# A change to a kernel

A Trainium2 kernel in Tile for eight cores. Each change is traced through the code before it is run; then its result is given, and at the end why.

## The inputs

From the reference program:

~~~python
kernel_name = 'mk_decoder_postln_d1_seqx_r4_80c8ec'
~~~

The reference program's inputs, by name, type and shape, before any split over the cores:

~~~text
x: bfloat16 [2, 512, 1024]
ctx_4096: bfloat16 [2, 1024, 1024]
L0_attn_Wq: bfloat16 [1024, 32, 32]
L0_attn_bq: bfloat16 [32, 32]
L0_attn_Wk: bfloat16 [1024, 32, 8]
L0_attn_bk: bfloat16 [32, 8]
L0_attn_Wv: bfloat16 [1024, 32, 8]
L0_attn_bv: bfloat16 [32, 8]
L0_xattn_x1_scale: bfloat16 [1]
L0_xattn_x1_zp: bfloat16 [1]
L0_xattn_x2_scale: bfloat16 [1]
L0_xattn_x2_zp: bfloat16 [1]
L0_ffn_gate_w: bfloat16 [1024, 8]
L0_ffn_up_w: bfloat16 [1024, 2048]
L0_ffn_down_w: bfloat16 [2048, 1024]
L0_ffn_fc1_w: bfloat16 [1024, 512]
L0_ffn_fc2_w: bfloat16 [512, 1024]
L0_ffn_expert_w: bfloat16 [512, 512]
L0_ffn_ln_gamma: bfloat16 [1024]
L0_ffn_ln_beta: bfloat16 [1024]
~~~

## The kernel

This version passes the check below.

~~~python
import concourse.bass as bass
import concourse.tile as tile
from concourse import mybir
from concourse.libnrt import PhysicalAddress, get_dma_mask_from_physical, logical_to_physical_core_id
from concourse.masks import make_identity
BF = mybir.dt.bfloat16
F32 = mybir.dt.float32
F16 = mybir.dt.float16
ACT = mybir.ActivationFunctionType
ALU = mybir.AluOpType
AX = mybir.AxisListType
EPS = 1e-5
QD = (64, 64, 128)
def input_shard_spec():
    return {
        "x": ("core_a", ("core_b", "hbm"), None),
        "ctx_4096": ("core_a", ("core_b", "hbm"), None),
        "L0_attn_Wq": (("core_b", "hbm"), None, None),
    }
def chip(arm):
    rank = arm.logical % 8
    phys = [logical_to_physical_core_id(arm.logical - rank + r, arm.node_id_4, trn_type="TRN2") for r in range(8)]
    return rank, arm.pa.phys, phys
def send(cc, arm, dst, src, sem, done):
    rank, me, phys = chip(arm)
    mask = get_dma_mask_from_physical(me, me)
    dsts = [bass.Dst(dst, write_sem=sem.sem)]
    for r in (rank ^ 2, rank ^ 3, rank ^ 1):
        pa = PhysicalAddress.from_phys(phys[r])
        assert get_dma_mask_from_physical(me, phys[r]) == mask
        dsts.append(bass.Dst(dst, rid=pa.rid, pnc=pa.pnc, write_sem=sem.sem))
    cc.remote_dma_fused([bass.RemoteDMATransfer(dma_engine_mask=mask, srcs=[src], dsts=dsts)], local_sem=done)
    return bin(mask).count("1")
def kernel(tc: tile.TileContext, ins: dict, outs: list) -> None:
    nc = tc.nc
    pid = nc.partition_id()
    with (
        nc.allow_low_precision("bf16 activations"),
        tc.sbuf_pool(name="w", bufs=1) as wp,
        tc.sbuf_pool(name="p", bufs=2) as pp,
        tc.psum_pool(name="ps", bufs=1) as ps,
    ):
        gath = wp.tile([128, 8, 2, 512], BF, name="gath")
        wqs = [wp.tile([128, 8, n], BF, name="wqs%d" % i) for i, n in enumerate(QD)]
        c16 = [wp.tile([128, 4, 1026], F16, name="c16_%d" % i) for i in range(2)]
        order = (1, 2, 3, 4, 5, 6, 7)
        halves = {1: (7, 8), 2: (0, 1), 3: (2, 3)}
        o_d = outs[0].rearrange("b s n -> (b s) n")
        with tc.collective(replica_groups=[list(range(8))], shared_outs=[gath[:]] + [t[:] for t in wqs + c16], sems=16) as cc:
            with tc.manual_schedule():
                fin = body(tc, nc, cc, ins, wp, pp, ps, wqs, c16)
            for arm in tc.SwitchCoreId([mybir.EngineType.Pool], n=256):
                rank, me, phys = chip(arm)
                cc.wait_inc(cc.sems[9], 16, block_collective=True)
                def put(to, slot, src, sem):
                    pa = PhysicalAddress.from_phys(phys[to])
                    mask = get_dma_mask_from_physical(me, phys[to])
                    cc.remote_dma(slot, src, remote_sem=cc.sems[sem], pid=pa.pnc, routing_id=pa.rid, dma_engine_mask=mask)
                def got(frm, slot, sem):
                    n = bin(get_dma_mask_from_physical(phys[frm], me)).count("1")
                    cc.wait_inc(cc.sems[sem], n, acquire=[slot])
                whole = {4: 4, 5: 5, 6: 15, 7: 6}
                if rank == 0:
                    for r in order:
                        if r in halves:
                            for h in (1, 0):
                                got(r, gath[:, r, h, :], halves[r][1 - h])
                        else:
                            got(5 if r == 7 else r, gath[:, r, :, :], whole[r])
                elif rank in halves:
                    for h in (1, 0):
                        put(0, gath[:, rank, h, :], fin[:, h], halves[rank][1 - h])
                elif rank == 7:
                    put(5, gath[:, 7, :, :], fin, 6)
                else:
                    put(0, gath[:, rank, :, :], fin, whole[rank])
                    if rank == 5:
                        got(7, gath[:, 7, :, :], 6)
                        put(0, gath[:, 7, :, :], gath[:, 7, :, :], 6)
        o_h = o_d.rearrange("t (h n) -> t h n", h=2)
        with tc.If(pid == 0):
            for r, n, h in ((0, 1, 1), (0, 1, 0), (1, 1, 1), (1, 1, 0), (2, 2, 1), (4, 1, None), (2, 1, 0), (5, 1, None), (3, 1, 0), (6, 1, None), (7, 1, None)):
                to = o_h[128 * r:128 * r + 128 * n].rearrange("(r p) h n -> p r h n", p=128)
                src = gath[:, r:r + n] if r else fin.rearrange("p (r h) n -> p r h n", r=1)
                if h is not None:
                    to, src = to[:, :, h, :], src[:, :, h, :]
                nc.sync.dma_start(out=to, in_=src)
def body(tc, nc, cc, ins, wp, pp, ps, wqs, c16):
    pe, dve, act, pool, sp = nc.tensor, nc.vector, nc.scalar, nc.gpsimd, nc.sync
    def W(shape, dt, name):
        return wp.tile(shape, dt, name=name)
    def small(n, name, dt=F32):
        return wp.tile([128, n], dt, name=name)
    def bank(tag, shape=(128, 512), dt=F32, name=None):
        return ps.tile(list(shape), dt, name=name or "ps_" + tag, tag=tag, bufs={"A": 2, "S": 2, "M": 2}.get(tag, 1))
    xs = W([128, 1024], BF, "xs")
    wq = W([128, 2, 1024], BF, "wq")
    wq_mine = [W([128, 2, n], BF, "wq_mine%d" % i) for i, n in enumerate(QD)]
    wk = W([128, 8, 256], BF, "wk")
    wv = W([128, 8, 256], BF, "wv")
    cx = W([128, 2, 1024], BF, "cx")
    cq = W([128, 2, 1026], F16, "cq")
    fc1 = W([128, 8, 512], BF, "fc1")
    gate = W([128, 8, 8], BF, "gate")
    up = W([128, 8, 2048], BF, "up")
    ew = W([128, 4, 512], BF, "ew")
    down = W([128, 16, 1024], BF, "down")
    fc2 = W([128, 4, 1024], BF, "fc2")
    rows = W([128, 1536], BF, "rows")
    sc = W([128, 4], BF, "sc")
    warm = W([128, 128], BF, "warm")
    ident = W([128, 128], BF, "ident")
    make_identity(nc, ident[:])
    dve.memset(warm[:], 0.0)
    row0 = W([128, 128], BF, "row0")
    dve.memset(row0[:], 0.0)
    dve.memset(row0[0:1, :], 1.0)
    dve.memset(rows[:, 0:1536], 0.0)
    ident16 = W([128, 128], F16, "ident16")
    ones = W([128, 128], BF, "ones")
    pool.memset(ones[:], 1.0)
    eps = W([128, 1], F32, "eps")
    dve.memset(eps[:], EPS)
    dve.tensor_copy(ident16[:], ident[:])
    act.preload_act_table_set("natural_log_exp_and_others")
    for i, n in enumerate(("L0_xattn_x1_scale", "L0_xattn_x1_zp", "L0_xattn_x2_scale", "L0_xattn_x2_zp")):
        (act if i < 2 else pool).dma_start(out=sc[:, i:i + 1], in_=ins[n][:].partition_broadcast(128))
    def row(name, at, n):
        src = ins[name]
        src = src.rearrange("(o d) h -> o (d h)", o=1) if len(src.shape) == 2 else src.rearrange("(o n) -> o n", o=1)
        sp.dma_start(out=rows[0:1, at:at + n], in_=src)
    kt = lambda w: w.rearrange("(k p) n -> p k n", p=128)
    kv = lambda w: w.rearrange("(k p) d g -> p k (d g)", p=128)
    for i in range(2):
        sp.dma_start(out=wq[:, i, :], in_=kv(ins["L0_attn_Wq"])[:, i, :])
    sp.dma_start(out=xs[:], in_=ins["x"][0])
    for i in range(2):
        sp.dma_start(out=wk[:, 4 * i:4 * i + 4, :], in_=kv(ins["L0_attn_Wk"])[:, 4 * i:4 * i + 4, :])
    row("L0_attn_bk", 1024, 256)
    row("L0_attn_bq", 0, 1024)
    junk = bank("A", name="junk")
    for _ in range(20):
        pe.matmul(junk[:, 0:128], lhsT=warm[:], rhs=warm[:], start=True, stop=True)
    wq4 = [wq[:, i, :].rearrange("p (c r) -> p c r", r=4) for i in range(2)]
    wsum = [bank("S", (128, 2, 64), name="wsum"), bank("S", (128, 192), name="wsum")]
    for i in range(2):
        for r in range(4):
            pe.matmul(wsum[0][:, i, :], lhsT=ident[:], rhs=wq4[i][:, 0:64, r], start=(r == 0), stop=(r == 3))
        if i == 0:
            for _ in range(5):
                pe.matmul(junk[:, 0:128], lhsT=warm[:], rhs=warm[:], start=True, stop=True)
    act.copy(wq_mine[0][:], wsum[0][:])
    for r in range(4):
        pe.matmul(wsum[1][:], lhsT=ident[:], rhs=wq4[1][:, 64:256, r], start=(r == 0), stop=(r == 3))
    for i, c in ((1, 0), (2, 64)):
        n = QD[i]
        act.copy(wq_mine[i][:, 1, :], wsum[1][:, c:c + n])
        dve.tensor_reduce(wq_mine[i][:, 0, :], wq4[0][:, 64 + c:64 + c + n, :], axis=AX.X, op=ALU.add)
    dve.tensor_copy(wv[0:1, 0, 0:1], wq_mine[1][0:1, 1, 0:1])
    for arm in tc.SwitchCoreId([mybir.EngineType.Pool], n=256):
        rank = arm.logical % 8
        for i in range(3):
            slot = wqs[i][:, 2 * (rank % 4):2 * (rank % 4) + 2, :]
            n = send(cc, arm, slot, wq_mine[i][:], cc.sems[12 + i], cc.sems[9])
            cc.wait_inc(cc.sems[9], n, acquire_for_writing=[wq_mine[i][:]])
    for i in range(3):
        cc.wait_inc(cc.sems[12 + i], 64, acquire=[wqs[i][:]])
    def filler(n, tile_):
        for _ in range(n):
            pe.matmul(tile_, lhsT=warm[:], rhs=warm[:], start=True, stop=True)
    def transposed(src, dt, idn, name, evac):
        t = W([128, 8, 128], dt, "t_" + name)
        for h in range(2):
            tp = bank("TV"[h], (128, 4, 128), dt, "tp_" + name)
            for k in range(4):
                pe.transpose(tp[:, k, :], src[:, 512 * h + 128 * k:512 * h + 128 * k + 128], idn[:])
            evac(h, t[:, 4 * h:4 * h + 4, :], tp[:])
        return t
    def copy2(h, o, i):
        if h == 0:
            dve.tensor_copy(o, i)
        else:
            act.copy(o, i)
    xT = transposed(xs, BF, ident, "x", copy2)
    xr = small(256, "xr")
    xs4 = xs[:].rearrange("p (c r) -> p c r", r=4)
    dve.tensor_reduce(xr[:, 0:128], xs4[:, 0:128, :], axis=AX.X, op=ALU.add)
    pool.tensor_tensor(out=xr[:, 128:256], in0=xs4[:, 128:256, 0], in1=xs4[:, 128:256, 1], op=ALU.add)
    for r in (2, 3):
        pool.tensor_tensor(out=xr[:, 128:256], in0=xr[:, 128:256], in1=xs4[:, 128:256, r], op=ALU.add)
    scf = small(4, "scf")
    dve.tensor_copy(scf[:], sc[:])
    rs = small(4, "rs")
    dve.reciprocal(rs[:], scf[:])
    offs = small(4, "offs")
    dve.tensor_scalar(out=offs[:], in0=scf[:], scalar1=1024.0, scalar2=None, op0=ALU.add)
    noff = small(1, "noff")
    act.activation(noff[:], offs[:, 1:2], ACT.Copy, scale=-1.0)
    noff2 = small(1, "noff2")
    act.activation(noff2[:], offs[:, 3:4], ACT.Copy, scale=-1.0)
    lnrs = small(1, "lnrs")
    act.activation(lnrs[:], rs[:, 0:1], ACT.Ln)
    sp.dma_start(out=wv[:], in_=kv(ins["L0_attn_Wv"]))
    row("L0_attn_bv", 1280, 256)
    sp.dma_start(out=cx[:], in_=kt(ins["ctx_4096"][0]))
    sp.dma_start(out=fc1[:], in_=kt(ins["L0_ffn_fc1_w"]))
    sp.dma_start(out=gate[:], in_=kt(ins["L0_ffn_gate_w"]))
    up_d = kt(ins["L0_ffn_up_w"])
    k_sb = W([128, 32, 8], BF, "k_sb")
    q_sb = W([128, 32, 8], BF, "q_sb")
    v_sb = W([128, 8, 32], BF, "v_sb")
    bq4 = rows[:, 0:1024].rearrange("p (c r) -> p r c", r=4)
    def kv_proj(w, b, tag):
        t = bank(tag, (128, 256), name="kv_ps")
        for k in range(8):
            pe.matmul(t[:], lhsT=xT[:, k, :], rhs=w[:, k, :], start=(k == 0), stop=False)
        pe.matmul(t[:], lhsT=row0[:], rhs=rows[:, b:b + 256], start=False, stop=True)
        return t
    filler(4, junk[:, 0:128])
    t = kv_proj(wk, 1024, "M")
    dve.tensor_copy(k_sb[:].rearrange("p e g -> p (e g)"), t[:])
    q_ps = [bank("A", (128, 64), name="q_ps"), bank("S", (128, 64), name="q_ps"), bank("S", (128, 128), name="q_ps")]
    parts = [slice(0, 64), slice(64, 128), slice(128, 256)]
    for i in range(3):
        for r in range(4):
            pe.matmul(q_ps[i][:], lhsT=row0[:], rhs=bq4[:, r, parts[i]], start=(r == 0), stop=False)
        for k in range(8):
            pe.matmul(q_ps[i][:], lhsT=xT[:, k, :], rhs=wqs[i][:, k, :], start=False, stop=(k == 7))
        act.copy(q_sb[:].rearrange("p d g -> p (d g)")[:, parts[i]], q_ps[i][:])
    s1 = small(5, "s1")
    s2 = small(5, "s2")
    sq = wk[:, 0:4, :].rearrange("p a b -> p (a b)")
    act.activation(sq, xs[:], ACT.Copy, scale=1 / 1024.0, accum_out=s1[:, 0:1])
    act.activation(sq, xs[:], ACT.Square, scale=1 / 32.0, accum_out=s2[:, 0:1])
    y1 = [bank("M", name="y1") for _ in range(2)]
    for h in range(2):
        pe.matmul(y1[h][:], lhsT=ident[:], rhs=xs[:, 512 * h:512 * h + 512], start=True, stop=True)
    DV = GV = 6
    p1s, ss, p2s, avs = {}, {}, {}, {}
    def P1(q, dv=DV):
        p1s[q] = p1 = pp.tile([128, 8, 32, 8], BF, name="p1", tag="p1", bufs=3)
        for eng, lo, hi in ((dve, 0, dv), (pool, dv, 8)):
            n = hi - lo
            eng.tensor_tensor(
                out=p1[:, lo:hi],
                in0=q_sb[:, 8 * q + lo:8 * q + hi, None, :].broadcast_to([128, n, 32, 8]),
                in1=k_sb[:, None, :, :].broadcast_to([128, n, 32, 8]),
                op=ALU.mult,
            )
    def S(q, mid=None):
        ss[q] = s = bank("S", (128, 8, 32), name="s")
        for g in range(8):
            if g == 4 and mid:
                mid()
            pe.matmul(s[:].rearrange("p d e -> p (d e)"), lhsT=ident[:], rhs=p1s[q][:, :, :, g].rearrange("p d e -> p (d e)"), start=(g == 0), stop=(g == 7))
    nms = {}
    def NM(q):
        nms[q] = nm = pp.tile([128, 8], BF, name="nm", tag="nm")
        dve.tensor_reduce(nm[:], ss[q][:], axis=AX.X, op=ALU.max, negate=True)
    def MX(q):
        s = ss[q]
        pe.matmul(s[:], lhsT=ident[:], rhs=nms[q][:, :, None].broadcast_to([128, 8, 32]), start=False, stop=True, skip_group_check=True)
    def EX(q):
        p2s[q] = p2 = pp.tile([128, 9, 8, 32], BF, name="p2", tag="p2", bufs=3)
        act.activation(p2[:, 8], ss[q][:], ACT.Exp, scale=float(1.0 / 32 ** 0.5))
    def P2(q, parts=1):
        p2 = p2s[q]
        w = 32 // parts
        for c in range(parts):
            es = slice(w * c, w * c + w)
            for eng, lo, hi in ((pool, GV, 8), (dve, 0, GV)):
                n = hi - lo
                eng.tensor_tensor(
                    out=p2[:, lo:hi, :, es],
                    in0=p2[:, 8:9, :, es].broadcast_to([128, n, 8, w]),
                    in1=v_sb[:, lo:hi, None, es].broadcast_to([128, n, 8, w]),
                    op=ALU.mult,
                )
    def AV(q, mid=None, at=12):
        avs[q] = av = bank("VT"[q % 2], (128, 8, 9), name="av")
        for e in range(32):
            if e == at and mid:
                mid()
            pe.matmul(av[:], lhsT=ident[:], rhs=p2s[q][:, :, :, e].rearrange("p g d -> p d g"), start=(e == 0), stop=(e == 31))
    ats = {}
    sa = small(4, "sa")
    def AT1(q):
        av = avs[q]
        rc = pp.tile([128, 8], F32, name="rc", tag="rc")
        dve.reciprocal(rc[:], av[:, :, 8])
        ats[q] = at = pp.tile([128, 8, 8], BF, name="at", tag="at")
        dve.scalar_tensor_tensor(
            out=at[:], in0=av[:, :, 0:8], scalar=1.0, in1=rc[:, :, None].broadcast_to([128, 8, 8]),
            op0=ALU.mult, op1=ALU.mult, accum_out=sa[:, q:q + 1],
        )
    def MO(q):
        at = ats[q]
        atf = at[:].rearrange("p d g -> p (d g)")
        wt = pp.tile([128, 64], F32, name="wt", tag="wt")
        dve.scalar_tensor_tensor(out=wt[:], in0=xr[:, 64 * q:64 * q + 64], scalar=0.5, in1=atf, op0=ALU.mult, op1=ALU.add)
        dve.scalar_tensor_tensor(out=s1[:, q + 1:q + 2], in0=sa[:, q:q + 1], scalar=4 / 1024.0, in1=s1[:, q:q + 1], op0=ALU.mult, op1=ALU.add)
        wj = pp.tile([128, 64], F32, name="wj", tag="wj")
        dve.tensor_tensor_reduce(
            out=wj[:], in0=atf, in1=wt[:], scale=4 / 1024.0, scalar=s2[:, q:q + 1],
            op0=ALU.mult, op1=ALU.add, accum_out=s2[:, q + 1:q + 2],
        )
    def AT2(q):
        at = ats[q]
        h, c = q // 2, 256 * (q % 2)
        pe.matmul(
            y1[h][:, c:c + 256], lhsT=ident[:],
            rhs=at[:].rearrange("p d g -> p (d g)")[:, :, None].broadcast_to([128, 64, 4]),
            start=False, stop=True, skip_group_check=True,
        )
    csum = small(2, "csum")
    def CC(k):
        dve.tensor_scalar(out=cx[:, k, :], in0=cx[:, k, :], scalar1=lo[:], scalar2=hi[:], op0=ALU.max, op1=ALU.min)
    def CA(k):
        act.activation(cq[:, k, 0:1024], cx[:, k, :], ACT.Identity, bias=offs[:, 3:4], scale=rs[:, 2:3], accum_out=csum[:, k:k + 1])
        act.activation(cq[:, k, 1024:1025], csum[:, k:k + 1], ACT.Identity, bias=noff2[:], scale=1.0 / 1024)
    def CS(k, then):
        for arm in tc.SwitchCoreId([mybir.EngineType.Pool], n=256):
            n = send(cc, arm, c16[k][:, arm.logical % 4, :], cq[:, k, :], cc.sems[10 + k], cc.sems[9])
            then()
            if k == 0:
                cc.wait_inc(cc.sems[9], n, acquire_for_writing=[cq[:, k, :]])
        cc.wait_inc(cc.sems[10 + k], 64, acquire=[c16[k][:]])
    def mx(q):
        if q not in nms:
            NM(q)
        MX(q)
        EX(q)
    P1(0, 7)
    lo = small(1, "lo")
    dve.scalar_tensor_tensor(out=lo[:], in0=scf[:, 3:4], scalar=-1.0, in1=scf[:, 2:3], op0=ALU.mult, op1=ALU.mult)
    hi = small(1, "hi")
    dve.scalar_tensor_tensor(out=hi[:], in0=scf[:, 2:3], scalar=255.0, in1=lo[:], op0=ALU.mult, op1=ALU.add)
    P1(1)
    S(0)
    P1(2)
    t = kv_proj(wv, 1280, "A")
    act.copy(v_sb[:], t[:].rearrange("p (e g) -> p g e", g=8))
    mx(0)
    CC(0)
    CC(1)
    dve.memset(cq[:, :, 1025:1026], 1.0)
    S(1)
    P2(0)
    CA(0)
    CS(0, lambda: pool.memset(up[0:1, 0, 0:1], 0.0))
    sp.dma_start(out=up[:, :, 0:512], in_=up_d[:, :, 0:512])
    S(2, mid=lambda: mx(1))
    P1(3)
    NM(2)
    AV(0)
    P2(1)
    CA(1)
    mx(2)
    AT1(0)
    S(3)
    CS(1, lambda: pool.memset(up[0:1, 0, 512:513], 0.0))
    for c in range(1, 4):
        sp.dma_start(out=up[:, :, 512 * c:512 * c + 512], in_=up_d[:, :, 512 * c:512 * c + 512])
    gam = W([128, 1024], BF, "gam")
    bet = W([128, 1024], BF, "bet")
    sp.dma_start(out=bet[:], in_=ins["L0_ffn_ln_beta"][:].partition_broadcast(128))
    sp.dma_start(out=gam[:], in_=ins["L0_ffn_ln_gamma"][:].partition_broadcast(128))
    sp.dma_start(out=ew[:], in_=kt(ins["L0_ffn_expert_w"]))
    sp.dma_start(out=fc2[:], in_=kt(ins["L0_ffn_fc2_w"]))
    dn_d = kt(ins["L0_ffn_down_w"])
    for h in range(2):
        for c in range(2):
            sp.dma_start(out=down[:, 8 * c:8 * c + 8, 512 * h:512 * h + 512], in_=dn_d[:, 8 * c:8 * c + 8, 512 * h:512 * h + 512])
    P2(2)
    AV(1, mid=lambda: mx(3), at=26)
    AT2(0)
    s12 = small(1, "s12")
    dve.tensor_tensor(out=s12[:], in0=scf[:, 0:1], in1=scf[:, 2:3], op=ALU.mult)
    ns12 = small(1, "ns12")
    dve.tensor_scalar(out=ns12[:], in0=s12[:], scalar1=-1.0, scalar2=None, op0=ALU.mult)
    MO(0)
    ns12z = small(1, "ns12z")
    dve.tensor_tensor(out=ns12z[:], in0=ns12[:], in1=offs[:, 3:4], op=ALU.mult)
    AT1(1)
    P2(3)
    AV(2, mid=lambda: AT2(1), at=20)
    y01 = W([128, 512], F32, "y01")
    act.copy(y01[:], y1[0][:])
    AT1(2)
    MO(1)
    MO(2)
    AV(3, mid=lambda: AT2(2), at=26)
    AT1(3)
    MO(3)
    AT2(3)
    junk = bank("A", name="junk2")
    filler(26, junk[:, 0:128])
    def ln_rstd(var, bias, name):
        l = small(1, name + "_l")
        act.activation(l[:], var, ACT.Ln, bias=bias)
        r = small(1, name + "_r")
        act.activation(r[:], l[:], ACT.Exp, scale=-0.5)
        return r
    mean1 = s1[:, 4:5]
    em = small(1, "em")
    dve.scalar_tensor_tensor(out=em[:], in0=mean1, scalar=mean1, in1=eps[:], op0=ALU.mult, op1=ALU.subtract, reverse1=True)
    l1 = small(1, "l1")
    act.activation(l1[:], s2[:, 4:5], ACT.Ln, bias=em[:])
    qa = small(1, "qa")
    act.activation(qa[:], l1[:], ACT.Exp, scale=-0.5, bias=lnrs[:])
    qb = small(1, "qb")
    dve.scalar_tensor_tensor(out=qb[:], in0=mean1, scalar=qa[:], in1=offs[:, 1:2], op0=ALU.mult, op1=ALU.subtract, reverse1=True)
    q1 = W([128, 1024], F16, "q1")
    def qclamp(cs):
        z = q1[:, cs]
        dve.tensor_scalar(out=z, in0=z, scalar1=1024.0, scalar2=1279.0, op0=ALU.max, op1=ALU.min)
    qt = [slice(256 * c, 256 * c + 256) for c in range(4)]
    q1T = W([128, 8, 128], F16, "q1T")
    qtp = [bank(t, (128, 2, 128), F16, "tp_q1") for t in "TVSA"]
    def qtr(c):
        for j in range(2):
            pe.transpose(qtp[c][:, j, :], q1[:, 256 * c + 128 * j:256 * c + 128 * j + 128], ident16[:])
    def qevac(c):
        to, frm = q1T[:, 2 * c:2 * c + 2, :], qtp[c][:]
        if c % 2:
            dve.tensor_scalar(out=to, in0=frm, scalar1=offs[:, 1:2], scalar2=None, op0=ALU.subtract)
        else:
            act.activation(to, frm, ACT.Identity, bias=noff[:])
    for c in (2, 3):
        act.activation(q1[:, qt[c]], y1[1][:, 256 * c - 512:256 * c - 256], ACT.Identity, bias=qb[:], scale=qa[:])
    for c, eng in ((0, dve), (1, pool)):
        eng.tensor_scalar(out=q1[:, qt[c]], in0=y01[:, qt[c]], scalar1=qa[:], scalar2=qb[:], op0=ALU.mult, op1=ALU.add)
    for c in range(4):
        qclamp(qt[c])
        qtr(c)
    for c in range(4):
        qevac(c)
    x1n = W([128, 1024], BF, "x1n")
    xa = small(1, "xa")
    dve.tensor_tensor(out=xa[:], in0=qa[:], in1=scf[:, 0:1], op=ALU.mult)
    xo = small(1, "xo")
    dve.tensor_scalar(out=xo[:], in0=mean1, scalar1=xa[:], scalar2=-1.0, op0=ALU.mult, op1=ALU.mult)
    o = [bank("S", name="o0"), bank("S", (128, 256), name="o1"), bank("A", (128, 256), name="o2")]
    ocols = [slice(0, 512), slice(512, 768), slice(768, 1024)]
    x2 = wk[:, 0:4, :].rearrange("p a b -> p (a b)")
    x2T = W([128, 8, 128], BF, "x2T")
    def xmm(i, ks):
        for k in ks:
            pe.matmul(o[i][:], lhsT=q1T[:, k, :], rhs=c16[k % 2][:, k // 2, ocols[i]], start=(k == 0), stop=(k == 7))
    def xout(i):
        dve.scalar_tensor_tensor(out=x2[:, ocols[i]], in0=o[i][:], scalar=s12[:], in1=x1n[:, ocols[i]], op0=ALU.mult, op1=ALU.add)
    om = bank("T", (128, 2), name="om")
    tps = [bank("V", (128, 4, 128), BF, "tp_x2"), bank("T", (128, 4, 128), BF, "tp_x2")]
    def tpx(ks):
        for k in ks:
            pe.transpose(tps[k // 4][:, k % 4, :], x2[:, 128 * k:128 * k + 128], ident[:])
    def tevac(eng, a, b):
        t = tps[a // 4][:, a % 4:a % 4 + b - a, :]
        (act.copy if eng is act else dve.tensor_copy)(x2T[:, a:b, :], t)
    xmm(0, range(2))
    for k in range(8):
        pe.matmul(om[:], lhsT=q1T[:, k, :], rhs=c16[k % 2][:, k // 2, 1024:1026], start=(k == 0), stop=(k == 7))
    xmm(0, range(2, 8))
    xmm(1, range(8))
    xp = small(1, "xp")
    dve.tensor_scalar(out=xp[:], in0=om[:, 0:1], scalar1=ns12[:], scalar2=xo[:], op0=ALU.mult, op1=ALU.add)
    xq = small(1, "xq")
    dve.scalar_tensor_tensor(out=xq[:], in0=om[:, 1:2], scalar=ns12z[:], in1=xp[:], op0=ALU.mult, op1=ALU.add)
    act.activation(x1n[:, 0:512], y1[0][:], ACT.Identity, bias=xq[:], scale=xa[:])
    dve.tensor_scalar(out=x1n[:, 512:1024], in0=y1[1][:], scalar1=xa[:], scalar2=xq[:], op0=ALU.mult, op1=ALU.add)
    st2 = W([128, 2, 6], F32, "st2")
    lat = bank("A", (128, 4, 128), name="lat")
    def fc1_mm(ks):
        for m in range(4):
            for k in ks:
                pe.matmul(
                    lat[:, m, :], lhsT=fc1[:, k, 128 * m:128 * m + 128], rhs=x2T[:, k, :],
                    start=(m == 0 and k == 0), stop=(k == 7), skip_group_check=True,
                )
    xout(0)
    tpx(range(4))
    tevac(act, 0, 4)
    xmm(2, range(8))
    xout(1)
    tpx((4, 5))
    tevac(act, 4, 6)
    fc1_mm(range(4))
    xout(2)
    tpx((6, 7))
    tevac(dve, 6, 8)
    fc1_mm((4, 5))
    fc1_mm((6, 7))
    for h in range(2):
        dve.bn_stats(st2[:, h, :], x2[:, 512 * h:512 * h + 512])
    mv2 = small(2, "mv2")
    dve.bn_aggr(mv2[:], st2[:].rearrange("p a b -> p (a b)"))
    ve2 = small(1, "ve2")
    dve.tensor_scalar(out=ve2[:], in0=mv2[:, 1:2], scalar1=EPS, scalar2=None, op0=ALU.add)
    eps3 = small(1, "eps3")
    dve.tensor_scalar(out=eps3[:], in0=ve2[:], scalar1=ve2[:], scalar2=EPS, op0=ALU.mult, op1=ALU.mult)
    lg = bank("T", (128, 8), name="lg")
    for k in range(8):
        pe.matmul(lg[:], lhsT=x2T[:, k, :], rhs=gate[:, k, :], start=(k == 0), stop=(k == 7))
    lat_sb = W([128, 4, 128], BF, "lat_sb")
    act.copy(lat_sb[:], lat[:])
    rstd2 = ln_rstd(ve2[:], 0.0, "ln2")
    top = small(8, "top")
    dve.max(top[:], lg[:])
    rw = small(1, "rw")
    dve.tensor_tensor(out=rw[:], in0=top[:, 0:1], in1=top[:, 1:2], op=ALU.add)
    drw = W([128, 128], BF, "drw")
    dve.tensor_scalar(out=drw[:], in0=ident[:], scalar1=rw[:], scalar2=None, op0=ALU.mult)
    hT = W([128, 16, 128], BF, "hT")
    def up_chunk(c):
        hp = bank("S", (128, 4, 128), name="hp")
        for j in range(4):
            m = 4 * c + j
            for k in range(8):
                pe.matmul(hp[:, j, :], lhsT=up[:, k, 128 * m:128 * m + 128], rhs=x2T[:, k, :], start=(k == 0), stop=(k == 7))
        rT = pp.tile([128, 4, 128], BF, name="rT", tag="rT")
        act.activation(rT[:], hp[:], ACT.Relu)
        dve.tensor_tensor(out=hT[:, 4 * c:4 * c + 4, :], in0=rT[:], in1=rT[:], op=ALU.mult)
    up_chunk(0)
    rwb = bank("A", (128, 128), name="rwb")
    pe.matmul(rwb[:], lhsT=ones[:], rhs=drw[:], start=True, stop=True)
    rwb_sb = W([128, 128], F32, "rwb_sb")
    act.copy(rwb_sb[:], rwb[:])
    xb = wk[:, 4:8, :].rearrange("p a b -> p (a b)")
    act.activation(xb, x2, ACT.Copy, scale=rstd2[:])
    up_chunk(1)
    pool.tensor_tensor(out=xb, in0=xb, in1=bet[:], op=ALU.add)
    up_chunk(2)
    eo = bank("V", (128, 4, 128), name="eo")
    for m in range(4):
        for k in range(4):
            pe.matmul(eo[:, m, :], lhsT=ew[:, k, 128 * m:128 * m + 128], rhs=lat_sb[:, k, :], start=(k == 0), stop=(k == 3))
    eT = W([128, 4, 128], BF, "eT")
    dve.tensor_tensor(out=eT[:], in0=eo[:], in1=rwb_sb[:, None, :].broadcast_to([128, 4, 128]), op=ALU.mult)
    up_chunk(3)
    nident = W([128, 128], BF, "nident")
    dve.tensor_scalar(out=nident[:], in0=ident[:], scalar1=-1.0, scalar2=None, op0=ALU.mult)
    fg = wv[:, 0:4, :].rearrange("p a b -> p (a b)")
    djunk = xT[:].rearrange("p a b -> p (a b)")
    ajunk = xs
    cols = [slice(0, 512), slice(512, 768), slice(768, 896), slice(896, 1024)]
    last, head = cols[3], slice(0, 896)
    N = 1024.0
    def dots(out, a, b, scale, init=0.0, junk=None):
        dve.tensor_tensor_reduce(out=junk, in0=a, in1=b, scale=scale, scalar=init, op0=ALU.mult, op1=ALU.add, accum_out=out)
    stx = W([128, 2, 6], F32, "stx")
    for h in range(2):
        dve.bn_stats(stx[:, h, :], xb[:, 512 * h:512 * h + 512])
    mvx = small(2, "mvx")
    dve.bn_aggr(mvx[:], stx[:].rearrange("p a b -> p (a b)"))
    vxe = small(1, "vxe")
    dve.tensor_scalar(out=vxe[:], in0=mvx[:, 1:2], scalar1=EPS, scalar2=None, op0=ALU.add)
    xc = x2
    dve.tensor_scalar(out=xc, in0=xb, scalar1=mvx[:, 0:1], scalar2=None, op0=ALU.subtract)
    su = W([128, 3, 3], F32, "su")
    uu = small(3, "uu")
    sg = small(2, "sg")
    gg = small(1, "gg")
    act.activation(ajunk[:, head], gam[:, head], ACT.Copy, scale=-1.0, accum_out=sg[:, 0:1])
    act.activation(ajunk[:, head], gam[:, head], ACT.Square, scale=1 / 32.0, accum_out=gg[:])
    dots(sg[:, 1:2], xc[:, head], gam[:, head], -2 / N, junk=djunk[:, head])
    f = [bank("M", name="f0"), bank("M", (128, 256), name="f1"), bank("A", (128, 128), name="f2"), bank("T", (128, 128), name="f3")]
    st3 = W([128, 4, 6], F32, "st3")
    for i in range(4):
        c = cols[i]
        for m in range(16):
            pe.matmul(f[i][:], lhsT=hT[:, m, :], rhs=down[:, m, c], start=(m == 0), stop=False)
        for k in range(4):
            pe.matmul(f[i][:], lhsT=eT[:, k, :], rhs=fc2[:, k, c], start=False, stop=(k == 3))
        if i < 3:
            before = lambda j: su[:, i - 1, j:j + 1] if i else 0.0
            dots(su[:, i, 0:1], f[i][:], gam[:, c], 1.0, before(0), fg[:, c])
            dve.bn_stats(st3[:, i, :], f[i][:])
            act.activation(ajunk[:, c], fg[:, c], ACT.Square, scale=1 / 32.0, accum_out=uu[:, i:i + 1])
            dots(su[:, i, 1:2], fg[:, c], xc[:, c], 2 / N, before(1), djunk[:, c])
            n = c.stop - c.start
            at = (c.start + 512) % 1024
            dots(su[:, i, 2:3], fg[:, c], gam[:, c], -2 / N, before(2), djunk[:, at:at + n])
    uu3 = small(1, "uu3")
    dve.tensor_reduce(uu3[:], uu[:], axis=AX.X, op=ALU.add)
    dve.bn_stats(st3[:, 3, :], f[3][:])
    mv3 = small(2, "mv3")
    dve.bn_aggr(mv3[:], st3[:].rearrange("p a b -> p (a b)"))
    m3 = mv3[:, 0:1]
    ycols = [slice(512, 896), last, slice(0, 384), slice(384, 512)]
    y3 = [bank(b, (128, c.stop - c.start), name="y3") for b, c in zip("SVSM", ycols)]
    for i in (0, 2, 3):
        pe.matmul(y3[i][:], lhsT=ident[:], rhs=fg[:, ycols[i]], start=True, stop=False)
    l3 = small(1, "l3")
    act.activation(l3[:], mv3[:, 1:2], ACT.Ln, bias=eps3[:])
    dm = W([128, 128], BF, "dm")
    pool.tensor_scalar(out=dm[:], in0=ident[:], scalar1=m3, scalar2=-1.0, op0=ALU.mult, op1=ALU.mult)
    for i in (0, 2, 3):
        pe.matmul(y3[i][:], lhsT=dm[:], rhs=gam[:, ycols[i]], start=False, stop=False)
    se = small(1, "se")
    dve.scalar_tensor_tensor(out=fg[:, last], in0=f[3][:], scalar=m3, in1=gam[:, last], op0=ALU.subtract, op1=ALU.mult, accum_out=se[:])
    s3 = W([128, 1], BF, "s3")
    act.activation(s3[:], l3[:], ACT.Exp, scale=0.5)
    ee1 = small(1, "ee1")
    act.activation(ajunk[:, last], fg[:, last], ACT.Square, scale=1 / 32.0, accum_out=ee1[:])
    n = small(2, "n")
    dve.scalar_tensor_tensor(out=n[:], in0=sg[:], scalar=m3, in1=su[:, 2, 0:2], op0=ALU.mult, op1=ALU.add)
    t = small(1, "t")
    pool.tensor_scalar(out=t[:], in0=gg[:], scalar1=m3, scalar2=su[:, 2, 2:3], op0=ALU.mult, op1=ALU.add)
    ee0 = small(1, "ee0")
    pool.tensor_scalar(out=ee0[:], in0=t[:], scalar1=m3, scalar2=uu3[:], op0=ALU.mult, op1=ALU.add)
    pe.matmul(y3[1][:], lhsT=ident[:], rhs=fg[:, last], start=True, stop=False)
    m4 = small(1, "m4")
    dve.tensor_scalar(out=m4[:], in0=n[:, 0:1], scalar1=se[:], scalar2=1 / N, op0=ALU.add, op1=ALU.mult)
    xi = small(1, "xi")
    dve.scalar_tensor_tensor(out=xi[:], in0=s3[:], scalar=vxe[:], in1=n[:, 1:2], op0=ALU.mult, op1=ALU.add)
    dr = W([128, 128], BF, "dr")
    dve.tensor_scalar(out=dr[:], in0=ident[:], scalar1=s3[:], scalar2=None, op0=ALU.mult)
    xe = small(1, "xe")
    dots(xe[:], fg[:, last], xc[:, last], 2 / N, xi[:], djunk[:, 0:128])
    for i in range(4):
        pe.matmul(y3[i][:], lhsT=dr[:], rhs=xc[:, ycols[i]], start=False, stop=True)
    ve = small(1, "ve")
    dve.scalar_tensor_tensor(out=ve[:], in0=m4[:], scalar=m4[:], in1=ee0[:], op0=ALU.mult, op1=ALU.subtract, reverse1=True)
    v4 = small(1, "v4")
    dve.scalar_tensor_tensor(out=v4[:], in0=s3[:], scalar=xe[:], in1=ve[:], op0=ALU.mult, op1=ALU.add)
    rstd4 = ln_rstd(v4[:], ee1[:], "ln4")
    nmr4 = small(1, "nmr4")
    dve.tensor_scalar(out=nmr4[:], in0=m4[:], scalar1=rstd4[:], scalar2=-1.0, op0=ALU.mult, op1=ALU.mult)
    fin = W([128, 1024], BF, "fin")
    for i in range(4):
        c = ycols[i]
        if i in (0, 3):
            dve.tensor_scalar(out=fin[:, c], in0=y3[i][:], scalar1=m4[:], scalar2=rstd4[:], op0=ALU.subtract, op1=ALU.mult)
        else:
            act.activation(fin[:, c], y3[i][:], ACT.Identity, bias=nmr4[:], scale=rstd4[:])
    return fin[:].rearrange("p (h n) -> p h n", h=2)
~~~

## The check

Each version is built for the chip and then run in the instruction-level simulator with its race detector on. The run must end, and the outputs must be finite and agree with the reference within bounds. A version can fail by a data race, a semaphore race, a deadlock, NaN or inf, wrong values, a read of memory that it has not written, or a refusal by the build. The simulator fills memory that was never written with NaN and refuses most reads of bytes that still belong to an earlier tile. Tile gives a tile its slot at its first write; tiles of one tag take their slots in the order in which the code first writes them, while other ready work may be reordered; a deadlock over slots is found when the kernel is built.

## Change 1, to the kernel above

~~~diff
--- before.py
+++ after.py
@@ -16,6 +16,7 @@
         "x": ("core_a", ("core_b", "hbm"), None),
         "ctx_4096": ("core_a", ("core_b", "hbm"), None),
         "L0_attn_Wq": (("core_b", "hbm"), None, None),
+        "L0_ffn_expert_w": (("core_b", "hbm"), None),
     }
 def chip(arm):
     rank = arm.logical % 8
@@ -43,12 +44,13 @@
         gath = wp.tile([128, 8, 2, 512], BF, name="gath")
         wqs = [wp.tile([128, 8, n], BF, name="wqs%d" % i) for i, n in enumerate(QD)]
         c16 = [wp.tile([128, 4, 1026], F16, name="c16_%d" % i) for i in range(2)]
+        em = wp.tile([128, 4, 1024], BF, name="em")
         order = (1, 2, 3, 4, 5, 6, 7)
         halves = {1: (7, 8), 2: (0, 1), 3: (2, 3)}
         o_d = outs[0].rearrange("b s n -> (b s) n")
-        with tc.collective(replica_groups=[list(range(8))], shared_outs=[gath[:]] + [t[:] for t in wqs + c16], sems=16) as cc:
+        with tc.collective(replica_groups=[list(range(8))], shared_outs=[gath[:]] + [t[:] for t in wqs + c16 + [em]], sems=17) as cc:
             with tc.manual_schedule():
-                fin = body(tc, nc, cc, ins, wp, pp, ps, wqs, c16)
+                fin = body(tc, nc, cc, ins, wp, pp, ps, wqs, c16, em)
             for arm in tc.SwitchCoreId([mybir.EngineType.Pool], n=256):
                 rank, me, phys = chip(arm)
                 cc.wait_inc(cc.sems[9], 16, block_collective=True)
@@ -85,7 +87,7 @@
                 if h is not None:
                     to, src = to[:, :, h, :], src[:, :, h, :]
                 nc.sync.dma_start(out=to, in_=src)
-def body(tc, nc, cc, ins, wp, pp, ps, wqs, c16):
+def body(tc, nc, cc, ins, wp, pp, ps, wqs, c16, em_all):
     pe, dve, act, pool, sp = nc.tensor, nc.vector, nc.scalar, nc.gpsimd, nc.sync
     def W(shape, dt, name):
         return wp.tile(shape, dt, name=name)
@@ -103,7 +105,7 @@
     fc1 = W([128, 8, 512], BF, "fc1")
     gate = W([128, 8, 8], BF, "gate")
     up = W([128, 8, 2048], BF, "up")
-    ew = W([128, 4, 512], BF, "ew")
+    ew = W([128, 512], BF, "ew")
     down = W([128, 16, 1024], BF, "down")
     fc2 = W([128, 4, 1024], BF, "fc2")
     rows = W([128, 1536], BF, "rows")
@@ -203,8 +205,10 @@
     sp.dma_start(out=wv[:], in_=kv(ins["L0_attn_Wv"]))
     row("L0_attn_bv", 1280, 256)
     sp.dma_start(out=cx[:], in_=kt(ins["ctx_4096"][0]))
-    sp.dma_start(out=fc1[:], in_=kt(ins["L0_ffn_fc1_w"]))
-    sp.dma_start(out=gate[:], in_=kt(ins["L0_ffn_gate_w"]))
+    sp.dma_start(out=ew[:], in_=ins["L0_ffn_expert_w"][:, :])
+    sp.dma_start(out=fc2[:], in_=kt(ins["L0_ffn_fc2_w"]))
+    bet = W([128, 1024], BF, "bet")
+    sp.dma_start(out=bet[:], in_=ins["L0_ffn_ln_beta"][:].partition_broadcast(128))
     up_d = kt(ins["L0_ffn_up_w"])
     k_sb = W([128, 32, 8], BF, "k_sb")
     q_sb = W([128, 32, 8], BF, "q_sb")
@@ -322,8 +326,7 @@
         for arm in tc.SwitchCoreId([mybir.EngineType.Pool], n=256):
             n = send(cc, arm, c16[k][:, arm.logical % 4, :], cq[:, k, :], cc.sems[10 + k], cc.sems[9])
             then()
-            if k == 0:
-                cc.wait_inc(cc.sems[9], n, acquire_for_writing=[cq[:, k, :]])
+            cc.wait_inc(cc.sems[9], n, acquire_for_writing=[cq[:, k, :]])
         cc.wait_inc(cc.sems[10 + k], 64, acquire=[c16[k][:]])
     def mx(q):
         if q not in nms:
@@ -347,9 +350,17 @@
     S(1)
     P2(0)
     CA(0)
-    CS(0, lambda: pool.memset(up[0:1, 0, 0:1], 0.0))
-    sp.dma_start(out=up[:, :, 0:512], in_=up_d[:, :, 0:512])
-    S(2, mid=lambda: mx(1))
+    CS(0, lambda: pool.memset(fc1[0:1, 0, 0:1], 0.0))
+    sp.dma_start(out=fc1[:], in_=kt(ins["L0_ffn_fc1_w"]))
+    sp.dma_start(out=gate[:], in_=kt(ins["L0_ffn_gate_w"]))
+    ewp = bank("A", (128, 4, 128), BF, name="ewp")
+    def ew_transposed():
+        for m in range(4):
+            pe.transpose(ewp[:, m, :], ew[:, 128 * m:128 * m + 128], ident[:])
+    def mid():
+        ew_transposed()
+        mx(1)
+    S(2, mid=mid)
     P1(3)
     NM(2)
     AV(0)
@@ -358,19 +369,13 @@
     mx(2)
     AT1(0)
     S(3)
-    CS(1, lambda: pool.memset(up[0:1, 0, 512:513], 0.0))
-    for c in range(1, 4):
+    CS(1, lambda: pool.memset(up[0:1, 0, 0:1], 0.0))
+    for c in range(4):
         sp.dma_start(out=up[:, :, 512 * c:512 * c + 512], in_=up_d[:, :, 512 * c:512 * c + 512])
     gam = W([128, 1024], BF, "gam")
-    bet = W([128, 1024], BF, "bet")
-    sp.dma_start(out=bet[:], in_=ins["L0_ffn_ln_beta"][:].partition_broadcast(128))
     sp.dma_start(out=gam[:], in_=ins["L0_ffn_ln_gamma"][:].partition_broadcast(128))
-    sp.dma_start(out=ew[:], in_=kt(ins["L0_ffn_expert_w"]))
-    sp.dma_start(out=fc2[:], in_=kt(ins["L0_ffn_fc2_w"]))
-    dn_d = kt(ins["L0_ffn_down_w"])
-    for h in range(2):
-        for c in range(2):
-            sp.dma_start(out=down[:, 8 * c:8 * c + 8, 512 * h:512 * h + 512], in_=dn_d[:, 8 * c:8 * c + 8, 512 * h:512 * h + 512])
+    ewT = wq[:, 1, 0:512].rearrange("p (m k) -> p m k", m=4)
+    act.copy(ewT, ewp[:])
     P2(2)
     AV(1, mid=lambda: mx(3), at=26)
     AT2(0)
@@ -392,9 +397,16 @@
     AV(3, mid=lambda: AT2(2), at=26)
     AT1(3)
     MO(3)
+    emp = [bank("A", name="emp") for _ in range(2)]
+    def em_mm(h, ms):
+        for m in ms:
+            pe.matmul(emp[h][:], lhsT=ewT[:, m, :], rhs=fc2[:, m, 512 * h:512 * h + 512], start=(m == 0), stop=(m == 3))
+    em_mm(0, range(3))
     AT2(3)
-    junk = bank("A", name="junk2")
-    filler(26, junk[:, 0:128])
+    em_mm(0, (3,))
+    em_mm(1, range(4))
+    junk = bank("V", name="junk2")
+    filler(6, junk[:, 0:128])
     def ln_rstd(var, bias, name):
         l = small(1, name + "_l")
         act.activation(l[:], var, ACT.Ln, bias=bias)
@@ -416,7 +428,9 @@
         dve.tensor_scalar(out=z, in0=z, scalar1=1024.0, scalar2=1279.0, op0=ALU.max, op1=ALU.min)
     qt = [slice(256 * c, 256 * c + 256) for c in range(4)]
     q1T = W([128, 8, 128], F16, "q1T")
-    qtp = [bank(t, (128, 2, 128), F16, "tp_q1") for t in "TVSA"]
+    qtp = [bank(t, (128, 2, 128), F16, "tp_q1") for t in "TV"]
+    qs = bank("S", (128, 4, 128), F16, "tp_q1")
+    qtp += [qs[:, 0:2, :], qs[:, 2:4, :]]
     def qtr(c):
         for j in range(2):
             pe.transpose(qtp[c][:, j, :], q1[:, 256 * c + 128 * j:256 * c + 128 * j + 128], ident16[:])
@@ -435,7 +449,20 @@
         qtr(c)
     for c in range(4):
         qevac(c)
-    x1n = W([128, 1024], BF, "x1n")
+    em_mine = wq[:, 0, :]
+    for h in range(2):
+        act.copy(em_mine[:, 512 * h:512 * h + 512], emp[h][:])
+    for arm in tc.SwitchCoreId([mybir.EngineType.Pool], n=256):
+        send(cc, arm, em_all[:, arm.logical % 4, :], em_mine, cc.sems[16], cc.sems[9])
+        pool.memset(down[0:1, 0, 0:1], 0.0)
+        pool.memset(down[0:1, 0, 512:513], 0.0)
+    cc.wait_inc(cc.sems[16], 64, acquire=[em_all[:]])
+    dn_d = kt(ins["L0_ffn_down_w"])
+    for c in range(2):
+        sp.dma_start(out=down[:, 8 * c:8 * c + 8, 0:512], in_=dn_d[:, 8 * c:8 * c + 8, 0:512])
+    for n in (512, 768):
+        sp.dma_start(out=down[:, :, n:n + 256], in_=dn_d[:, :, n:n + 256])
+    x1n = fc2[:, 2, :]
     xa = small(1, "xa")
     dve.tensor_tensor(out=xa[:], in0=qa[:], in1=scf[:, 0:1], op=ALU.mult)
     xo = small(1, "xo")
@@ -501,8 +528,6 @@
     lg = bank("T", (128, 8), name="lg")
     for k in range(8):
         pe.matmul(lg[:], lhsT=x2T[:, k, :], rhs=gate[:, k, :], start=(k == 0), stop=(k == 7))
-    lat_sb = W([128, 4, 128], BF, "lat_sb")
-    act.copy(lat_sb[:], lat[:])
     rstd2 = ln_rstd(ve2[:], 0.0, "ln2")
     top = small(8, "top")
     dve.max(top[:], lg[:])
@@ -510,7 +535,7 @@
     dve.tensor_tensor(out=rw[:], in0=top[:, 0:1], in1=top[:, 1:2], op=ALU.add)
     drw = W([128, 128], BF, "drw")
     dve.tensor_scalar(out=drw[:], in0=ident[:], scalar1=rw[:], scalar2=None, op0=ALU.mult)
-    hT = W([128, 16, 128], BF, "hT")
+    hT = fc2[:, 0:2, :].rearrange("p a (b n) -> p (a b) n", n=128)
     def up_chunk(c):
         hp = bank("S", (128, 4, 128), name="hp")
         for j in range(4):
@@ -525,17 +550,13 @@
     pe.matmul(rwb[:], lhsT=ones[:], rhs=drw[:], start=True, stop=True)
     rwb_sb = W([128, 128], F32, "rwb_sb")
     act.copy(rwb_sb[:], rwb[:])
+    eT = W([128, 4, 128], BF, "eT")
+    dve.tensor_tensor(out=eT[:], in0=lat[:], in1=rwb_sb[:, None, :].broadcast_to([128, 4, 128]), op=ALU.mult)
     xb = wk[:, 4:8, :].rearrange("p a b -> p (a b)")
     act.activation(xb, x2, ACT.Copy, scale=rstd2[:])
     up_chunk(1)
     pool.tensor_tensor(out=xb, in0=xb, in1=bet[:], op=ALU.add)
     up_chunk(2)
-    eo = bank("V", (128, 4, 128), name="eo")
-    for m in range(4):
-        for k in range(4):
-            pe.matmul(eo[:, m, :], lhsT=ew[:, k, 128 * m:128 * m + 128], rhs=lat_sb[:, k, :], start=(k == 0), stop=(k == 3))
-    eT = W([128, 4, 128], BF, "eT")
-    dve.tensor_tensor(out=eT[:], in0=eo[:], in1=rwb_sb[:, None, :].broadcast_to([128, 4, 128]), op=ALU.mult)
     up_chunk(3)
     nident = W([128, 128], BF, "nident")
     dve.tensor_scalar(out=nident[:], in0=ident[:], scalar1=-1.0, scalar2=None, op0=ALU.mult)
@@ -570,7 +591,7 @@
         for m in range(16):
             pe.matmul(f[i][:], lhsT=hT[:, m, :], rhs=down[:, m, c], start=(m == 0), stop=False)
         for k in range(4):
-            pe.matmul(f[i][:], lhsT=eT[:, k, :], rhs=fc2[:, k, c], start=False, stop=(k == 3))
+            pe.matmul(f[i][:], lhsT=eT[:, k, :], rhs=em_all[:, k, c], start=False, stop=(k == 3))
         if i < 3:
             before = lambda j: su[:, i - 1, j:j + 1] if i else 0.0
             dots(su[:, i, 0:1], f[i][:], gam[:, c], 1.0, before(0), fg[:, c])
~~~

### Trace

1. The hunks in order.
- `input_shard_spec` shards `L0_ffn_expert_w` by `("core_b", "hbm")`.
- `kernel` makes `em = wp.tile([128, 4, 1024], BF, name="em")`, adds it to `shared_outs`, raises `sems` to 17 and passes it on.
- `body` receives it as `em_all`.
- `ew` shrinks to [128, 512].
- The loads of `ew`, `fc2` and `bet` move up; those of `fc1` and `gate` move behind `CS(0)`.
- `CS` waits on `sems[9]` for both k.
- `ewp` (PSUM tag A) takes transposes in the middle of `S(2)`; all `up` loads follow `CS(1)`.
- `ewT` lies in `wq[:, 1, 0:512]`.
- Two `emp` banks (tag A) hold the product with `fc2`; `junk2` moves to tag V.
- `qtp` is T, V and two halves of one S bank.
- `em_mine` lies in `wq[:, 0, :]`, is sent on `sems[16]`, and the `down` loads follow.
- `x1n` and `hT` become parts of `fc2`; `lat_sb` and `eo` vanish; `eT` is made from `lat`; the final matmuls read `em_all`.

2. Is the algebra kept? The old chain is lat·ew, scaled by rw, times fc2. The new one is lat scaled by rw, times (ew·fc2). With `ew` as 128 rows per core, `ewT[:, m, :]` is the transpose of column block m. `em_mm` sums m = 0..3 with `start=(m == 0)` and `stop=(m == 3)`, giving 128 rows of ew·fc2. Rank r fills `em_all[:, r % 4, :]`, and the last matmul pairs `eT[:, k, :]` with `em_all[:, k, c]`. Four blocks of 128 make 512, so indices agree. One extra bf16 rounding of the product replaces that of `lat_sb`, a change of the same kind.

3. Do the semaphores add up? The old run had three weight sends and `CS(0)` waited, with `CS(1)` left for `cc.wait_inc(cc.sems[9], 16, block_collective=True)`. Now `CS(1)` is waited inside its arm, and the one `em_mine` send remains for that final wait. `sems[16]` is the seventeenth entry; nothing else uses it. Four senders of 16 give 64, the same figure as `sems[12 + i]`. Counts close.

4. PSUM tag A, two slots, in write order: `junk`, `q_ps`, `kv_ps` of wv, `ewp`, `emp` 0, `emp` 1, `o2`, `lat`, `rwb`, `f2`. `ewp` comes after `act.copy(q_sb...)` and the fillers. `emp` 1 needs `ewp` freed by `act.copy(ewT, ewp[:])`, which is earlier. `o2` and `lat` need the two `em_mine` copies, earlier than `xmm(2, ...)`. `rwb` is written while `lat` still lives, but it can take the slot of `o2`, freed by `xout(2)`. `f2` comes after `eT`. No cycle.

5. Tags V, T and S. `av` of q = 2 is on V and is read by `AT1(2)` before `junk2`; q = 3 is on T. `qtp[0]` on T waits for `AT1(3)`, `qtp[1]` on V for the fillers. `qs` takes one S slot, as the former S member did. ACT and DVE both read the `qs` bank in `qevac(2)` and `qevac(3)`; Tile serializes pairs of engines on one bank within a tensor, so no collision follows. `y3` on V follows `tp_x2`. These close.

6. Reused SBUF. `wq` is last read by the weight sums and `tensor_reduce`, long before `act.copy(ewT, ...)`. `ewT` (half 1) and `em_mine` (half 0) are disjoint. `fc2[:, 0:2, :]` is 2048 elements, 16 × 128 for `hT`; `x1n` is slice 2. All follow the last `em_mm` read, and Tile tracks that WAR. The `eT` instruction has one PSUM input, `lat`, and an SBUF one, `rwb_sb`, which is legal by the Trainium skill's PSUM page on VectorE inputs. The memsets of `fc1`, `up` and `down` are overwritten by later DMAs on tracked bytes.

7. SBUF space: at most 8192 bytes are added for `em`; 3072 for `ew`, 2048 for `x1n`, 1024 for `lat_sb` and 4096 for `hT` go. The total does not grow.

8. Names next. `W` and `small` are `return wp.tile(..., name=name)`, with no explicit tag and no variable at the call. All these tiles live together in a pool with `bufs=1`, so the slot key can only come from `name`. That is why lists carry `"wqs%d"`, `"c16_%d"` and `"wq_mine%d"`. Is every name still single? The body has `em = small(1, "em")`, written by `dve.scalar_tensor_tensor(out=em[:], in0=mean1, ...)`. The new shared tile is `wp.tile([128, 4, 1024], BF, name="em")` in the same pool. The Python parameter was renamed `em_all`, but the tile's name was not. Two tiles thus share tag "em" and one slot.

9. What does one slot do here? `em[:]` of the large tile is listed in `shared_outs` when the collective opens, since peers need its address and may write it. If the large tile holds the slot from there, the small `em` must wait for its release. That release depends on all accessors, the last being `rhs=em_all[:, k, c]` in the final matmuls. Those need `eT`, from `lat`, from `x2T`, from `q1T`, from `q1`, from `qa`, from `l1`, whose bias is `em[:]`. The small tile's write therefore waits on a reader that depends on it: a cycle.

10. Could the order be the other way? If the slot were taken only at the send, the small `em` would come first and be free after `l1`, and no cycle would arise locally. However, a remote peer could then land its block while this core still holds the small tile there. How `tc.collective` claims `shared_outs` is not in the printed lines; a fixed claim at entry is the likelier reading.

11. Weighing: algebra, semaphore counts, PSUM rotation and reused bytes hold. The shared name "em" in a one-slot pool is the fault met first, as a slot cycle that the build finds. The remaining doubt is whether the pool keys slots by `name` and when the collective claims its buffers. The forecast is a deadlock.

Verdict before the run: it deadlocks (chance of passing: 24 in 100).

### Result

The version deadlocked.

~~~text
concourse.bass_interp.DeadlockException: Deadlock detected!
Tile em_3710 (needed by I-3711, InstTensorScalarPtr from kernel.py::418) is waiting for a slot of tag 'em' (without tag= or offset=, a tile's tag is its name) of pool 'w' (bufs=1); all of that tag's slots are held by em_116.
If the tiles on a line above must be live at the same time, raise bufs= for their tag or give some of them another tag.
Core 0, ins I-3713, InstActivation from kernel.py::420 deadlocked waiting for instruction I-3711, InstTensorScalarPtr from kernel.py::418 to complete in instruction I-3713
Core 0, ins I-3715, InstActivation from kernel.py::422 deadlocked waiting for instruction I-3713, InstActivation from kernel.py::420 to complete in instruction I-3715
Core 0, ins I-3717, InstTensorScalarPtr from kernel.py::424 deadlocked waiting for instruction I-3715, InstActivation from kernel.py::422 to complete in instruction I-3717
Core 0, ins I-3717, InstTensorScalarPtr from kernel.py::424 deadlocked waiting for instruction I-3711, InstTensorScalarPtr from kernel.py::418 to start in instruction I-3717
Core 0, ins I-3723, InstActivation from kernel.py::444 deadlocked waiting for instruction I-3717, InstTensorScalarPtr from kernel.py::424 to complete in instruction I-3723
Core 0, ins I-3723, InstActivation from kernel.py::444 deadlocked waiting for instruction I-3715, InstActivation from kernel.py::422 to complete in instruction I-3723
Core 0, ins I-3724, InstActivation from kernel.py::444 deadlocked waiting for instruction I-3717, InstTensorScalarPtr from kernel.py::424 to complete in instruction I-3724
Core 0, ins I-3724, InstActivation from kernel.py::444 deadlocked waiting for instruction I-3715, InstActivation from kernel.py::422 to complete in instruction I-3724
Core 0, ins I-3724, InstActivation from kernel.py::444 deadlocked waiting for instruction I-3723, InstActivation from kernel.py::444 to start in instruction I-3724
Core 0, ins I-3725, InstTensorScalarPtr from concourse/k
~~~

## Trying a fix

Steps 8 and 9 found this fault: waiting em_3710, first written by I-3711, is the small bias tile, and em_116 is the shared tile holding tag 'em' with bufs=1. The change's tile needs its own name; no other name in pool 'w' repeats.

~~~diff
--- before.py
+++ after.py
@@ -45,5 +45,5 @@
         wqs = [wp.tile([128, 8, n], BF, name="wqs%d" % i) for i, n in enumerate(QD)]
         c16 = [wp.tile([128, 4, 1026], F16, name="c16_%d" % i) for i in range(2)]
-        em = wp.tile([128, 4, 1024], BF, name="em")
+        em = wp.tile([128, 4, 1024], BF, name="em_all")
         order = (1, 2, 3, 4, 5, 6, 7)
         halves = {1: (7, 8), 2: (0, 1), 3: (2, 3)}
~~~

With name="em_all" the two tiles have separate slots, so I-3711 no longer waits for the final matmuls. The space total still falls, because 10240 bytes go and 8192 come. A fault hidden behind the deadlock is possible in the rotation of tag A, in the reuse of fc2 and wq, or in the counts on sems[9] and sems[16]. Each of these closes on a recount, so a pass is likely. Chance of passing: 86 in 100.

The patched version passed the check.

The pass confirms that the deadlock over slots is gone and that no second fault stood behind it for the check; the patched version was not run on a chip. The patch cures the fault for the check. It adds no order, gives up no overlap and keeps every part of the change. Renaming the small tile in `em = small(1, "em")` is the other place to mend.

## Why change 1 failed

The rule that decides the case comes from the message: without `tag=` or `offset=`, a tile's tag is its name, and tiles of one tag share that tag's slots. Before change 1 the small tile made by `em = small(1, "em")` was alone under its name in the pool, so it never had to wait for another tile's release.

On a chip. The build stops while the instructions are being ordered, so no program exists and nothing reaches a chip.

The trace in hindsight. Steps 8 and 9 decided it and name the true cause. Step 10's open doubt is settled: the large tile came first and held the slot. Step 9's claim at entry rested on unseen `tc.collective` lines, and the result agrees with it. Step 8 inferred the key from `name`; the message confirms that.

Step 7 is right that the total does not grow: at most 8192 bytes come, 3072 + 2048 + 1024 + 4096 = 10240 go, so it shrinks by at least 2048. Steps 1 and 3 are wrong to say that `CS` waits on `sems[9]` and that `CS(1)` "is waited inside its arm": without `block_collective=True`, `cc.wait_inc` only announces the count and itself holds no engine; later writes of the `cq` slice named in `acquire_for_writing=` wait for it. The slip has no part in the deadlock, and the patched version passes with those lines as they are.

To carry over. When a change adds a tile with `name=` but no `tag=` or `offset=` to a Tile pool, search every helper that allocates from that pool for the same string. Tiles with that tag share its `bufs` slots, and the build deadlocks when more of them must be live at once than there are slots. Where `name=` is given, renaming the Python variable or parameter does not change the tag.
